# A change to a kernel

A Trainium2 kernel in Tile for eight cores. Each change is traced through the code before it is run; then its result is given, and at the end why.

## The inputs

From the reference program:

~~~python
kernel_name = 'mk_adj_preln_d1_adj_r2_6f2ef9'
~~~

The reference program's inputs, by name, type and shape, before any split over the cores:

~~~text
x: bfloat16 [16, 512, 384]
adj: bfloat16 [16, 512, 512]
L0_gnn_Wl: bfloat16 [2, 384, 384]
L0_gnn_bl: bfloat16 [2, 384]
L0_gnn_Ws: bfloat16 [2, 384, 384]
L0_gnn_bs: bfloat16 [2, 384]
L0_gnn_Wr: bfloat16 [2, 384, 384]
L0_gnn_br: bfloat16 [2, 384]
L0_gnn_ln_w: bfloat16 [2, 384]
L0_gnn_ln_b: bfloat16 [2, 384]
~~~

## The kernel

This version passes the check below.

~~~python
import contextlib
from concourse import bass, mybir
from concourse.libnrt import (
    PhysicalAddress,
    get_dma_mask_from_physical,
    logical_to_physical_core_id,
)
BF = mybir.dt.bfloat16
F32 = mybir.dt.float32
AF = mybir.ActivationFunctionType
OP = mybir.AluOpType
AX = mybir.AxisListType
S = 512
D = 384
NT = 4
NE = 3
W = 386
SCALE = float(D) ** -0.5
PT_DVE = {(0, 1): (1, 3), (1, 0): (1, 3)}
HT_DVE = {0: (1,), 1: (1,)}
BIAS_DVE = {}
def input_shard_spec():
    dp = (("core_a", "core_b", "hbm"), None, None)
    return {"x": dp, "adj": dp}
def kernel(tc, ins, outs):
    nc = tc.nc
    x, adj, out = ins["x"], ins["adj"], outs[0]
    groups = [list(range(8))]
    pieces = [(0, 0, 2), (0, 2, 2), (1, 0, 1), (1, 1, 1), (1, 2, 1), (1, 3, 1)]
    with (
        tc.tile_pool(name="const", bufs=1) as cp,
        tc.tile_pool(name="work", bufs=3) as wp,
        tc.tile_pool(name="small", bufs=8) as sp,
        tc.tile_pool(name="psum", bufs=2, space=bass.MemoryType.PSUM) as pp,
    ):
        x_sb = [cp.tile([128, NT, D], BF, name=f"x{b}") for b in range(2)]
        adj_sb = [cp.tile([128, NT, S], BF, name=f"adj{b}") for b in range(2)]
        wT = {(k, l): cp.tile([128, NE, D], BF, name=f"wT{k}{l}") for k in "lsr" for l in range(2)}
        bias = {k: cp.tile([128, 2, D], BF, name=f"bias{k}") for k in "lsr"}
        gb = cp.tile([128, 2, D], BF, name="gb")
        gbT_raw = cp.tile([128, 2, NE], BF, name="gbTr")
        gbT = cp.tile([128, 2, NE], F32, name="gbT")
        proj = {(k, b): cp.tile([128, NT, W], BF, name=f"proj{k}{b}") for k in "lsr" for b in range(2)}
        mine = {pc: cp.tile([128, pc[2], D], BF, name=f"mine{i}") for i, pc in enumerate(pieces)}
        recv = [cp.tile([128, 8, pc[2], D], BF, name=f"recv{i}") for i, pc in enumerate(pieces)]
        ident = cp.tile([128, 128], BF, name="ident")
        mul = cp.tile([128, 2, 128], BF, name="mul")
        warm = cp.tile([128, S], BF, name="warm")
        bx = [cp.tile([128, NT, D], BF, name=f"bx{b}") for b in range(2)]
        c5 = cp.tile([128, 1], F32, name="c5")
        def load_x(b):
            nc.sync.dma_start(out=x_sb[b][:], in_=x[b].rearrange("(t p) e -> p t e", p=128))
        def load_adj(b):
            nc.sync.dma_start(out=adj_sb[b][:], in_=adj[b].rearrange("(t p) e -> p t e", p=128))
        def load_w(k, l):
            src = ins[f"L0_gnn_W{k}"]
            nc.sync.dma_start_transpose(out=wT[k, l][:], in_=src[l])
        def load_gb(j):
            nc.sync.dma_start(out=gb[:, j], in_=ins[f"L0_gnn_ln_{'wb'[j]}"][1].partition_broadcast(128))
        def load_bias(l):
            for k in "lrs":
                nc.sync.dma_start(out=bias[k][:, l], in_=ins[f"L0_gnn_b{k}"][l].partition_broadcast(128))
        for t in range(NT):
            nc.sync.dma_start(out=x_sb[0][:, t], in_=x[0, t * 128 : (t + 1) * 128])
        load_w("l", 0)
        load_w("r", 0)
        load_w("s", 0)
        load_adj(0)
        load_gb(1)
        load_bias(0)
        load_x(1)
        load_adj(1)
        for j, n in enumerate("wb"):
            v = ins[f"L0_gnn_ln_{n}"]
            nc.sync.dma_start(
                out=gbT_raw[:, j], in_=v[0].rearrange("(c p) -> p c", p=128), allow_slow_non_contiguous=True
            )
        for k in "lrs":
            load_w(k, 1)
        load_bias(1)
        load_gb(0)
        nc.scalar.preload_act_table_set("natural_log_exp_and_others")
        nc.vector.memset(c5[:], 1e-5)
        nc.vector.memset(warm[:], 0.0)
        nc.gpsimd.memset(ident[:], 0.0)
        nc.gpsimd.affine_select(
            out=ident[:], in_=ident[:], compare_op=OP.not_equal, fill=1.0, base=0,
            pattern=[[-1, 128]], channel_multiplier=1,
        )
        nc.gpsimd.memset(mul[:], 1.0)
        nc.gpsimd.affine_select(
            out=mul[:, 0], in_=mul[:, 0], compare_op=OP.is_gt, fill=0.0, base=0,
            pattern=[[-1, 128]], channel_multiplier=1,
        )
        nc.gpsimd.affine_select(
            out=mul[:, 1], in_=mul[:, 1], compare_op=OP.is_gt, fill=0.0, base=0,
            pattern=[[1, 128]], channel_multiplier=-1,
        )
        for b in range(2):
            for k in "lr":
                nc.gpsimd.memset(proj[k, b][:, :, D : D + 1], 1.0)
        nc.gpsimd.tensor_copy(gbT[:], gbT_raw[:])
        last_pool = [None]
        def small(name, n=1):
            return sp.tile([128, n], F32, name=name, tag=name)
        def new_hT(b):
            return wp.tile([128, NE, S], BF, name="hT", tag=f"hT{b}", bufs=2)
        def prologue(b):
            hT = new_hT(b)
            scales = []
            for t in range(NT):
                st = sp.tile([128, 6], F32, name="st", tag="st")
                nc.vector.bn_stats(st[:], x_sb[b][:, t])
                mv = small("mv", 2)
                nc.vector.bn_aggr(mv[:], st[:])
                rs = small("rs")
                nc.scalar.activation(rs[:], mv[:, 1:2], AF.Ln, bias=c5[:])
                nc.scalar.activation(rs[:], rs[:], AF.Exp, scale=-0.5)
                scales.append((mv, rs))
            for t, (mv, rs) in enumerate(scales):
                n = wp.tile([128, D], BF, name="n", tag="n", bufs=8)
                nc.vector.tensor_scalar(n[:], x_sb[b][:, t], mv[:, 0:1], rs[:], op0=OP.subtract, op1=OP.mult)
                tp = pp.tile([128, NT, 128], BF, name="tp", tag="tp")
                for et in range(NE):
                    nc.tensor.transpose(tp[:, et], n[:, et * 128 : (et + 1) * 128], ident[:])
                dst = hT[:, :, t * 128 : (t + 1) * 128]
                if t % 2:
                    nc.scalar.activation(dst, tp[:, :NE], AF.Relu)
                else:
                    nc.vector.tensor_scalar_max(dst, tp[:, :NE], 0.0)
            hTs[b] = hT
        def layer(l, b, after=None, last=False):
            hT = hTs[b]
            PTs, ULs = [], []
            Z4 = sp.tile([128, NT], F32, name="Z4", tag="Z4")
            d4 = sp.tile([128, NT], F32, name="d4", tag="d4")
            S4 = sp.tile([128, NT], F32, name="S4", tag="S4")
            a4 = sp.tile([128, NT], F32, name="a4", tag="a4")
            m4 = sp.tile([128, NT], F32, name="m4", tag="m4")
            z4 = sp.tile([128, NT], F32, name="z4", tag="z4")
            e4 = sp.tile([128, NT], F32, name="e4", tag="e4")
            q4 = sp.tile([128, NT], F32, name="q4", tag="q4")
            for t in range(NT):
                u = pp.tile([128, S], F32, name="u", tag="u")
                for et in range(NE):
                    nc.tensor.matmul(
                        u[:], hT[:, et, t * 128 : (t + 1) * 128], hT[:, et], start=et == 0, stop=et == NE - 1
                    )
                mx = small("mx")
                nc.vector.reduce_max(mx[:], u[:], axis=AX.X)
                nm = small("nm")
                nc.vector.tensor_scalar_mul(nm[:], mx[:], -SCALE)
                E = wp.tile([128, S], BF, name="E", tag="E")
                nc.scalar.activation(E[:], u[:], AF.Exp, bias=nm[:], scale=SCALE, accum_out=Z4[:, t : t + 1])
                P = wp.tile([128, S], BF, name="P", tag="P", bufs=4)
                nc.vector.tensor_tensor(P[:], E[:], adj_sb[b][:, t], op=OP.mult)
                tp = pp.tile([128, NT, 128], BF, name="tp", tag="tp")
                others = [j for j in range(NT) if j != t]
                for i, j in enumerate(others + [t]):
                    nc.tensor.transpose(tp[:, i], P[:, j * 128 : (j + 1) * 128], ident[:])
                PT = wp.tile([128, NE, 128], BF, name="PT", tag="PT", bufs=8)
                if t in PT_DVE.get((l, b), ()):
                    nc.vector.tensor_copy(PT[:], tp[:, :NE])
                else:
                    nc.scalar.copy(PT[:], tp[:, :NE])
                UL = wp.tile([128, 2, 128], BF, name="UL", tag="UL", bufs=8)
                nc.vector.tensor_tensor(
                    UL[:], tp[:, NE].unsqueeze(1).broadcast_to([128, 2, 128]), mul[:], op=OP.mult
                )
                junk = wp.tile([128, 128], BF, name="junk", tag="junk")
                nc.vector.scalar_tensor_tensor(
                    junk[:], P[:, t * 128 : (t + 1) * 128], 1.0, ident[:], op0=OP.mult, op1=OP.mult,
                    accum_out=d4[:, t : t + 1],
                )
                if last:
                    nc.vector.scalar_tensor_tensor(
                        z4[:, t : t + 1], Z4[:, t : t + 1], 1e-10, d4[:, t : t + 1], op0=OP.mult, op1=OP.add
                    )
                PTs.append({j: PT[:, i] for i, j in enumerate(others)})
                ULs.append(UL)
            yield
            def project(k, j):
                ps = pp.tile([128, D], F32, name="pj", tag="pj")
                for dt in range(NE):
                    nc.tensor.matmul(
                        ps[:], hT[:, dt, j * 128 : (j + 1) * 128], wT[k, l][:, dt],
                        start=dt == 0, stop=dt == NE - 1,
                    )
                dst = proj[k, b][:, j, :D]
                if (k, j) in BIAS_DVE.get((l, b), ()):
                    nc.vector.tensor_tensor(dst, ps[:], bias[k][:, l], op=OP.add)
                else:
                    nc.scalar.copy(dst, ps[:])
                    last_pool[0] = nc.gpsimd.tensor_tensor(dst, dst, bias[k][:, l], op=OP.add)
            if not last:
                nc.vector.scalar_tensor_tensor(z4[:], Z4[:], 1e-10, d4[:], op0=OP.mult, op1=OP.add)
            nts = []
            c4 = wp.tile([128, NT, D], BF, name="c4", tag="c4", bufs=2)
            for j in range(NT):
                project("l", j)
            for j in range(2):
                project("r", j)
                project("s", j)
            def context(t):
                if 1 <= t < NT - 1:
                    project("r", t + 1)
                    project("s", t + 1)
                cx = pp.tile([128, D + 1], F32, name="cx", tag="cx")
                mms = [(PTs[t][j], proj["l" if j > t else "r", b][:, j, : D + 1]) for j in range(NT) if j != t]
                mms.append((ULs[t][:, 0], proj["l", b][:, t, : D + 1]))
                mms.append((ULs[t][:, 1], proj["r", b][:, t, : D + 1]))
                for i, (lt, rh) in enumerate(mms):
                    nc.tensor.matmul(cx[:], lt, rh, start=i == 0, stop=i == len(mms) - 1)
                hp = tc.high_priority() if last else contextlib.nullcontext()
                hp.__enter__()
                nc.vector.scalar_tensor_tensor(
                    c4[:, t], proj["s", b][:, t, :D], d4[:, t : t + 1], cx[:, :D],
                    op0=OP.mult, op1=OP.add, accum_out=a4[:, t : t + 1],
                )
                nc.vector.tensor_scalar_mul(m4[:, t : t + 1], a4[:, t : t + 1], -1.0 / D)
                nc.vector.tensor_tensor(S4[:, t : t + 1], cx[:, D : D + 1], z4[:, t : t + 1], op=OP.add)
                if last:
                    nc.vector.scalar_tensor_tensor(
                        e4[:, t : t + 1], S4[:, t : t + 1], 1e-12, S4[:, t : t + 1], op0=OP.mult, op1=OP.mult
                    )
                sq = wp.tile([128, D], BF, name="sq", tag="sq")
                nc.scalar.activation(
                    sq[:], c4[:, t], AF.Square, bias=m4[:, t : t + 1], accum_out=q4[:, t : t + 1]
                )
                hp.__exit__(None, None, None)
            def finish(t0, gn):
                g = slice(t0, t0 + gn)
                e = small(f"e{gn}", gn)
                if gn == 1:
                    e = e4[:, g]
                else:
                    nc.vector.scalar_tensor_tensor(e[:], S4[:, g], 1e-12, S4[:, g], op0=OP.mult, op1=OP.mult)
                rs = small(f"rs{gn}", gn)
                if gn == 1:
                    nc.scalar.activation(rs[:], q4[:, g], AF.Ln, bias=e, scale=1.0 / D)
                else:
                    nc.vector.scalar_tensor_tensor(e[:], q4[:, g], 1.0 / D, e[:], op0=OP.mult, op1=OP.add)
                    nc.scalar.activation(rs[:], e[:], AF.Ln)
                nc.scalar.activation(rs[:], rs[:], AF.Exp, scale=-0.5)
                for t in range(t0, t0 + gn):
                    n = wp.tile([128, D], BF, name="n", tag="n", bufs=8)
                    nc.vector.tensor_scalar(
                        n[:], c4[:, t], m4[:, t : t + 1], rs[:, t - t0 : t - t0 + 1], op0=OP.add, op1=OP.mult
                    )
                    if l == 0:
                        nts.append(n)
                    else:
                        pc = next(p for p in pieces if p[0] == b and p[1] <= t < p[1] + p[2])
                        nc.vector.tensor_tensor(n[:], n[:], gb[:, 0], op=OP.mult)
                        nc.vector.tensor_tensor(n[:], n[:], bx[b][:, t], op=OP.add)
                        nc.vector.tensor_tensor(mine[pc][:, t - pc[1]], n[:], x_sb[b][:, t], op=OP.max)
                if after is not None:
                    after(t0)
            if last:
                context(0)
                for t in range(1, NT):
                    context(t)
                    with tc.high_priority():
                        finish(t - 1, 1)
                with tc.high_priority():
                    finish(NT - 1, 1)
                return
            for t0 in (0, 2):
                context(t0)
                context(t0 + 1)
                yield
                finish(t0, 2)
                yield
            if l == 1:
                return
            out_hT = hTs[b] = new_hT(b)
            for et in range(NE):
                tp = pp.tile([128, NT, 128], BF, name="tp", tag="tp")
                for t in range(NT):
                    nc.tensor.transpose(tp[:, t], nts[t][:, et * 128 : (et + 1) * 128], ident[:])
                dst = out_hT[:, et].rearrange("p (a c) -> p a c", a=NT)
                if et in HT_DVE[b]:
                    nc.vector.tensor_scalar(
                        dst, tp[:], gbT[:, 0, et : et + 1], gbT[:, 1, et : et + 1], op0=OP.mult, op1=OP.add
                    )
                    nc.vector.tensor_scalar_max(dst, dst, 0.0)
                else:
                    nc.scalar.activation(
                        dst, tp[:], AF.Relu, bias=gbT[:, 1, et : et + 1], scale=gbT[:, 0, et : et + 1]
                    )
        ov = out.rearrange("(r two) (t p) e -> two t p r e", two=2, p=128)
        transfers = []
        for i in range(len(pieces)):
            transfers.append((i, 1, 4, 0, 128))
            if i < len(pieces) - 1:
                transfers.append((i, 4, 8, 0, 128))
            else:
                transfers += [(i, 4, 8, 0, 64), (i, 4, 8, 64, 128)]
        def exchange(cc, todo):
            for arm in tc.SwitchCoreId([mybir.EngineType.Pool, mybir.EngineType.SP]):
                rank = arm.logical % 8
                base = arm.logical - rank
                phys = [logical_to_physical_core_id(base + r, arm.node_id_4, trn_type="TRN2") for r in range(8)]
                masks = [get_dma_mask_from_physical(phys[r], phys[0]) for r in range(8)]
                moves = [(k, m) for k, m in enumerate(transfers) if m[0] in todo]
                if rank == 0:
                    cc.wait_entry_barrier(synchronizes=[recv[i][:] for i in todo])
                    own = set()
                    for k, (i, r0, r1, p0, p1) in moves:
                        b, t0, nt = pc = pieces[i]
                        if i not in own:
                            own.add(i)
                            for t in range(nt):
                                nc.sync.dma_start(out=ov[b, t0 + t, :, 0], in_=mine[pc][:, t])
                        n = sum(bin(m).count("1") for m in masks[r0:r1])
                        cc.wait_inc(cc.sems[k], n, acquire=[recv[i][p0:p1, r0:r1]])
                        for t in range(nt):
                            nc.sync.dma_start(out=ov[b, t0 + t, p0:p1, r0:r1], in_=recv[i][p0:p1, r0:r1, t])
                else:
                    pa = PhysicalAddress.from_phys(phys[0], node_id=arm.node_id_4)
                    for k, (i, r0, r1, p0, p1) in moves:
                        if r0 <= rank < r1:
                            cc.remote_dma(
                                recv[i][p0:p1, rank], mine[pieces[i]][p0:p1], remote_sem=cc.sems[k],
                                pid=pa.pnc, routing_id=pa.rid, dma_engine_mask=masks[rank],
                            )
        for i in range(10):
            u = pp.tile([128, S], F32, name="u", tag="u")
            nc.tensor.matmul(u[:], warm[:, :128], warm[:], start=True, stop=True)
        def residual(b):
            for t in range(NT):
                nc.gpsimd.tensor_tensor(bx[b][:, t], x_sb[b][:, t], gb[:, 1], op=OP.add)
        hTs = {}
        def run(gen, steps=None):
            n = 0
            while steps is None or n < steps:
                n += 1
                if next(gen, "end") == "end":
                    return
        prologue(0)
        residual(0)
        prologue(1)
        run(layer(0, 0))
        with tc.issue_after(last_pool[0].ins):
            residual(1)
        run(layer(0, 1))
        with tc.collective(
            replica_groups=groups, shared_outs=[r[:] for r in recv], sems=len(transfers)
        ) as cc:
            la = layer(1, 0, after=lambda t0: exchange(cc, [t0 // 2]))
            lb = layer(1, 1, last=True)
            run(la)
            run(lb)
            exchange(cc, [2, 3, 4, 5])
~~~

## The check

Each version is built for the chip and then run in the instruction-level simulator with its race detector on. The run must end, and the outputs must be finite and agree with the reference within bounds. A version can fail by a data race, a semaphore race, a deadlock, NaN or inf, wrong values, a read of memory that it has not written, or a refusal by the build. The simulator fills memory that was never written with NaN and refuses most reads of bytes that still belong to an earlier tile. Tile gives a tile its slot at its first write; tiles of one tag take their slots in the order in which the code first writes them, while other ready work may be reordered; a deadlock over slots is found when the kernel is built.

## Change 1, to the kernel above

~~~diff
--- before.py
+++ after.py
@@ -16,6 +16,7 @@
 NE = 3
 W = 386
 SCALE = float(D) ** -0.5
+P_DMA = ((0, 0), (0, 1))
 PT_DVE = {(0, 1): (1, 3), (1, 0): (1, 3)}
 HT_DVE = {0: (1,), 1: (1,)}
 BIAS_DVE = {}
@@ -129,6 +130,16 @@
                 else:
                     nc.vector.tensor_scalar_max(dst, tp[:, :NE], 0.0)
             hTs[b] = hT
+        def transpose_p(l, b, t, P, others):
+            tp = pp.tile([128, NT, 128], BF, name="tp", tag="tp")
+            for i, j in enumerate(others + [t]):
+                nc.tensor.transpose(tp[:, i], P[:, j * 128 : (j + 1) * 128], ident[:])
+            PT = wp.tile([128, NE, 128], BF, name="PT", tag="PT", bufs=8)
+            if t in PT_DVE.get((l, b), ()):
+                nc.vector.tensor_copy(PT[:], tp[:, :NE])
+            else:
+                nc.scalar.copy(PT[:], tp[:, :NE])
+            return {j: PT[:, i] for i, j in enumerate(others)}, tp[:, NE]
         def layer(l, b, after=None, last=False):
             hT = hTs[b]
             PTs, ULs = [], []
@@ -154,18 +165,17 @@
                 nc.scalar.activation(E[:], u[:], AF.Exp, bias=nm[:], scale=SCALE, accum_out=Z4[:, t : t + 1])
                 P = wp.tile([128, S], BF, name="P", tag="P", bufs=4)
                 nc.vector.tensor_tensor(P[:], E[:], adj_sb[b][:, t], op=OP.mult)
-                tp = pp.tile([128, NT, 128], BF, name="tp", tag="tp")
                 others = [j for j in range(NT) if j != t]
-                for i, j in enumerate(others + [t]):
-                    nc.tensor.transpose(tp[:, i], P[:, j * 128 : (j + 1) * 128], ident[:])
-                PT = wp.tile([128, NE, 128], BF, name="PT", tag="PT", bufs=8)
-                if t in PT_DVE.get((l, b), ()):
-                    nc.vector.tensor_copy(PT[:], tp[:, :NE])
-                else:
-                    nc.scalar.copy(PT[:], tp[:, :NE])
+                if (l, b) in P_DMA:
+                    PD = wp.tile([128, NT, 128], BF, name="PD", tag="PD", bufs=8)
+                    nc.sync.dma_start_transpose(out=PD[:], in_=P[:])
+                    ptv = {j: PD[:, j] for j in others}
+                    diag = PD[:, t]
+                else:
+                    ptv, diag = transpose_p(l, b, t, P, others)
                 UL = wp.tile([128, 2, 128], BF, name="UL", tag="UL", bufs=8)
                 nc.vector.tensor_tensor(
-                    UL[:], tp[:, NE].unsqueeze(1).broadcast_to([128, 2, 128]), mul[:], op=OP.mult
+                    UL[:], diag.unsqueeze(1).broadcast_to([128, 2, 128]), mul[:], op=OP.mult
                 )
                 junk = wp.tile([128, 128], BF, name="junk", tag="junk")
                 nc.vector.scalar_tensor_tensor(
@@ -176,7 +186,7 @@
                     nc.vector.scalar_tensor_tensor(
                         z4[:, t : t + 1], Z4[:, t : t + 1], 1e-10, d4[:, t : t + 1], op0=OP.mult, op1=OP.add
                     )
-                PTs.append({j: PT[:, i] for i, j in enumerate(others)})
+                PTs.append(ptv)
                 ULs.append(UL)
             yield
             def project(k, j):
~~~

### Trace

1. Hunks in order.
 - `P_DMA = ((0, 0), (0, 1))` names both layer-0 passes.
 - `transpose_p` receives the old code: tag "tp" in PSUM, tag "PT" in SBUF. It returns a dict of views and `tp[:, NE]`.
 - In `layer`, a branch is added. For layer 0, a tile `PD` [128, 4, 128] bf16, tag "PD", bufs=8, is filled by `nc.sync.dma_start_transpose(out=PD[:], in_=P[:])`. Otherwise `transpose_p` is called.
 - The `UL` product reads `diag` instead of `tp[:, NE]`.
 - `PTs.append(ptv)` replaces the inline dict.

2. Does the moved code keep its meaning for layer 1? `transpose_p(l, b, t, P, others)` gets every name it uses. `pp`, `wp`, `ident` and `PT_DVE` come from the enclosing scopes. For t=1, `others` is [0, 2, 3]; slot i=0 holds block 0, i=1 block 2, i=2 block 3, i=3 block 1. The dict is {0: PT0, 2: PT1, 3: PT2} and `tp[:, 3]` is the diagonal block, as before. The tags are explicit, so the new function scope does not rename a slot group. The name `tp` is local, but the returned view still refers to the tile, and the release depends on all accessors, the `UL` read included. This part is equivalent.

3. Does the DMA transpose give the right layout? The working call `nc.sync.dma_start_transpose(out=wT[k, l][:], in_=src[l])` maps a [384, 384] source to [128, 3, 384]. The projection contracts `hT[:, dt, ...]` with `wT[k, l][:, dt]`, so `wT[p, dt, e]` is `W[e, dt*128+p]`. The same rule with source P [128, 512] and output [128, 4, 128] gives `PD[p, j, r] = P[r, j*128+p]`. The old `tp[:, i]` for block j is `P[:, j*128:(j+1)*128]` transposed, which is the same matrix.

4. Are the block indices right? The new dict is `{j: PD[:, j] for j in others}`, by real block number and not by position.
 - t=0: keys 1, 2, 3 and diagonal `PD[:, 0]`.
 - t=2: keys 0, 1, 3 and diagonal `PD[:, 2]`.
 - t=3: keys 0, 1, 2 and diagonal `PD[:, 3]`.
 `context(t)` reads `PTs[t][j]` for `j != t` only, so each lookup finds its key. The DMA writes all four blocks of `PD`, so no read meets unwritten bytes. Both methods move bf16 values without arithmetic, so the numbers stay the same.

5. Is the transpose legal on this queue and memory? The Trainium skill's page on DMA asks for a HWDGE issuer, an SBUF destination, a 2-byte dtype, a partition dimension that is a multiple of 16, and 32-byte alignment. Here the issuer is SP, the destination is SBUF, the dtype is bf16, there are 128 partitions, and the tiles are 1024 B per partition. The source is SBUF rather than DRAM. The same page treats SBUF-to-SBUF work as a use of the crossbar (xbar transpose is its example of a fabric-bound transfer), so an SBUF source is not excluded. The builder's own checks on an SBUF source with a three-dimensional output are not printed; no printed line speaks for a refusal.

6. Can two transposing streams overlap? That page warns that transposes from two different streams corrupt each other silently. All of them here, `load_w` and the new one, are issued by `nc.sync`, which is one stream. No `nc.scalar` or `nc.gpsimd` transpose exists. Nothing here forms a second stream.

7. Could crossbar transposes meet remote writes? `cc.remote_dma` comes only from `exchange`, called in layer 1, and `P_DMA` covers layer 0 only. On a sender, `mine[pc]` depends on `finish` of layer 1, which depends on `hTs[b]` built from layer 0 of the same b. For b=0, the first `mine` could be ready while layer (0, 1) still transposes if the scheduler interleaves them. Tile serializes transposes against remote-DMA sends on the core. On rank 0, writes may arrive while it transposes. The page on hangs requires a cycle of remote writes among cores or SEngines with transposes. Ranks 1 to 7 write toward rank 0, and rank 0 sends no data; it calls `cc.wait_entry_barrier`, whose body is not printed. The pre-existing `load_w` transposes sit earlier in time, so this overlap is somewhat widened, but no printed line makes it a race of bytes: `recv` and `PD` are separate tiles.

8. Is there a wait cycle over slots? Tag "PD" is first written 4 times in layer (0, 0) and 4 times in (0, 1), 8 in all against bufs=8; no slot is ever reused. Tag "PT" is now written only in layer 1, 8 times against 8. Tag "P" has bufs=4: in (0, 1), t=0 takes the slot of (0, 0) t=0. Its release needs the DMA to have read P and the `junk` op to have run. Both depend on that P (and on `ident`, `PD` space and a `junk` slot), not on later work, so the slot comes free. Tag "UL" has 8 buffers and its first 8 users are layer 0. For (1, 0), the reuse waits on the context matmuls of (0, 0), which run earlier in program order. That is unchanged.

9. Can SP stall in a ring? SP carries the input loads, the 8 new transposes, then the exchange stores. The loads fill bufs=1 const tiles once and wait on no compute. A transpose waits on its VectorE `P`, which needs `E`, `adj_sb[b]` and `u`. `load_adj(0)` and `load_adj(1)` are written before them, and loads are ready at the start. Rank 0's `cc.wait_inc` is in layer 1, whose inputs need all transposes of its b; a wait in SP would need the senders' piece-0 data. Likely no cycle closes.

10. Do the reads wait for the DMA? `UL` on VectorE and the context matmuls on TensorE read `PD`, an ordinary pool tile, so Tile records read-after-write on the DMA's completion. The removed PSUM reads take their waits with them, and the `tp` rotation keeps only prologue, `HT` and layer-1 users, each with writer and reader in order.

11. Is the new operand of `UL` legal? `diag.unsqueeze(1)` on `PD[:, t]` gives [128, 1, 128], broadcast to [128, 2, 128]; `mul` has that shape. Both inputs are bf16 in SBUF from partition 0, so the quadrants agree. The matmul stationary `PD[:, j]` is [128, 128] bf16 with unit step, as `PT[:, i]` was.

12. Space: `PD` adds 8 × 1024 = 8192 B. The const tiles come to about 116,100 B and the work tiles about 53,250 B with `PD`. Near 169,400 B plus the small pool, this is far below 208 KiB. PSUM still has tags u, tp, pj, cx at 2 each: 8 banks.

13. Weighing: no printed line leads to a fault. The riskiest new access is the SBUF-source crossbar transpose into `PD`; `ptv = {j: PD[:, j] for j in others}` closes the indexing, and issue from `nc.sync` alone closes the stream hazard. A builder rule about SBUF sources, or an interplay with the collective, is the remaining doubt. The forecast is that it passes.

Verdict before the run: it passes the check (chance of passing: 79 in 100).

### Result

The version passed the check.

## Why change 1 passed

A near version failed with a data race:

~~~text
   bass_rust.RaceCondition: Serialization hazard on a cycle of cores: each core sends the next a remote DMA, all can be in flight at once, and on each core one crossbar transpose can be in flight together with the DMA that arrives and the one it sends.
   core 0 > core 1: I-803 (complete once core 1's semaphore $255 >= 12); core 1's transpose I-844 (complete once core 1's semaphore $116 >= 80)
   core 1 > core 0: I-803 (complete once core 0's semaphore $255 >= 6); core 0's transpose I-844 (complete once core 0's semaphore $116 >= 80)
~~~

From that version to this one:

~~~diff
--- before.py
+++ after.py
@@ -17,5 +17,5 @@
 W = 386
 SCALE = float(D) ** -0.5
-P_DMA = ((0, 0), (0, 1), (1, 0))
+P_DMA = ((0, 0), (0, 1))
 PT_DVE = {(0, 1): (1, 3), (1, 0): (1, 3)}
 HT_DVE = {0: (1,), 1: (1,)}
~~~

The easiest place to break was the crossbar transposes meeting the remote traffic of the exchange. `P_DMA = ((0, 0), (0, 1))` keeps every `nc.sync.dma_start_transpose(out=PD[:], in_=P[:])` in the two layer-0 passes. Both passes are traced before `with tc.collective(`, as are the `load_w` transposes.

The near version adds `(1, 0)`. `la = layer(1, 0, ...)` runs inside the collective block, so its transposes come after the collective has begun. The message shows the result: I-803 goes from core 0 to core 1 and back, while transpose I-844 can be in flight on both. I-803 is likely the collective's entry or ready signalling, since `exchange` gives rank 0 no `cc.remote_dma`; the message does not name the source line.

The rule is in the message and on the Trainium skill's hang page: remote writes must not close a cycle of cores that each have a transpose in flight with the write that arrives and the one sent. Tile serializes transposes against remote-DMA sends, but the message shows that this did not keep I-803 and I-844 apart in the near version. With all transposes traced first, a core's sends likely wait for its own transposes, so writes arriving early close no cycle. Separate byte ranges for `recv` and `PD` would not matter.

Indexing holds as well: `ptv = {j: PD[:, j] for j in others}` and `diag = PD[:, t]` use real block numbers, and eight `PD` tiles fit `bufs=8`.

On a chip. No chip run of this version is shown, and a pass in the simulator leaves that open.

The trace in hindsight. Step 7 met the decisive risk and saw that `P_DMA` is layer 0 only, but did not close it. It left the overlap "somewhat widened" and fell back on separate tiles, although this hazard needs no shared bytes. The order against `with tc.collective(` was the missing reason. Step 13 then ranked the SBUF-source transpose as the riskiest access.

Step 9 is wrong in tying the wait to `cc.wait_inc`, which here executes nothing and holds no engine. Later accesses to its acquired buffers wait; here these are the stores that read `recv`, and since `nc.sync` issues them, a wait in SP is still possible.

The 116,100 B, 53,250 B and 8-bank totals recount correctly. The run settles for the build that an SBUF source with this output shape is accepted. Step 7 rested on the unprinted body of `cc.wait_entry_barrier`.

To carry over. When a change moves work to crossbar DMA transposes in a multi-core kernel, check whether each one is traced before or inside the collective block, and whether remote signals as well as data could close a cycle of cores around transposes in flight.
